# A change to a kernel

A Trainium2 kernel in raw Bass. Each change is traced through the code before it is run; then its result is given, and at the end why.

## The inputs

From the reference program:

~~~python
kernel_name = 'mk_conv_seq_d2_conv_nchw512_0d2925'
_drawn_inputs = setup_inputs
def setup_inputs(seed: int = 0):
    np.random.seed(seed)
    _w = jnp.asarray
    def _rec_inputs():
        import jax
        import jax.numpy as jnp
        _gk = jax.random.key(seed)
        x = 7.22e-05 + 1 * jax.random.normal(jax.random.fold_in(_gk, 1), (4, 512, 64, 64), jnp.float32)
        return x
    x = _rec_inputs()
    def _L0_conv_setup():
        import jax, jax.numpy as jnp
        import numpy as np
        B, C, H, W = (4, 512, 64, 64)
        CI = C // 4
        key = jax.random.key(seed)
        ks = jax.random.split(key, 9)
        s = 1.0 / np.sqrt(C)
        si = 1.0 / np.sqrt(CI)
        return {'x': jax.random.normal(ks[0], (B, C, H, W), dtype=jnp.float32), 'wq': jax.random.uniform(ks[1], (CI, C), jnp.float32, -s, s), 'bq': jax.random.uniform(ks[2], (CI,), jnp.float32, -s, s), 'wk': jax.random.uniform(ks[3], (CI, C), jnp.float32, -s, s), 'bk': jax.random.uniform(ks[4], (CI,), jnp.float32, -s, s), 'wv': jax.random.uniform(ks[5], (CI, C), jnp.float32, -s, s), 'bv': jax.random.uniform(ks[6], (CI,), jnp.float32, -s, s), 'wo': jax.random.uniform(ks[7], (C, CI), jnp.float32, -si, si), 'bo': jax.random.uniform(ks[8], (C,), jnp.float32, -si, si)}
    _L0_conv_all = _L0_conv_setup()
    _L0_conv_in = {k: v for k, v in _L0_conv_all.items() if k in ('wq', 'bq', 'wk', 'bk', 'wv', 'bv', 'wo', 'bo', )}
    del _L0_conv_all
    def _L1_conv_setup():
        import jax, jax.numpy as jnp
        import numpy as np
        CB = 4
        CD = 128
        key = jax.random.key(seed)
        kx, kw = jax.random.split(key)
        x = jax.random.normal(kx, (8, 512, 128, 128), dtype=jnp.float32)
        wc = jax.random.normal(kw, (CB, CD, CD), dtype=jnp.float32) * 0.02
        return {'x': x, 'wc': wc}
    _L1_conv_all = _L1_conv_setup()
    _L1_conv_in = {k: v for k, v in _L1_conv_all.items() if k in ('wc', )}
    del _L1_conv_all
    return {
        "x": x,
        "L0_conv_wq": _L0_conv_in["wq"],
        "L0_conv_bq": _L0_conv_in["bq"],
        "L0_conv_wk": _L0_conv_in["wk"],
        "L0_conv_bk": _L0_conv_in["bk"],
        "L0_conv_wv": _L0_conv_in["wv"],
        "L0_conv_bv": _L0_conv_in["bv"],
        "L0_conv_wo": _L0_conv_in["wo"],
        "L0_conv_bo": _L0_conv_in["bo"],
        "L1_conv_wc": _L1_conv_in["wc"],
    }
def setup_inputs(seed=0):
    import zlib
    import numpy as np
    out = dict(_drawn_inputs(seed))
    spreads = {}
    factors = {'L0_conv_bq': 4.046, 'L0_conv_bk': 8.0, 'L0_conv_bv': 3.607}
    for name, (base, spread) in spreads.items():
        noise = np.random.default_rng([zlib.crc32(name.encode()), seed]).standard_normal(out[name].shape)
        drawn = base * np.exp(spread * noise) if base else spread * noise
        out[name] = jnp.asarray(drawn.astype(out[name].dtype))
    for name, factor in factors.items():
        out[name] = (out[name] * factor).astype(out[name].dtype)
    return out
~~~

## The kernel

This version passes the check below. Parts that the changes do not touch are left out, as marked.

~~~python
import concourse.bass as bass
from concourse import mybir
from contextlib import ExitStack
def attention_conv_kernel(nc: bass.Bass, x: bass.AP, wq: bass.AP, bq: bass.AP, wk: bass.AP,
                          bk: bass.AP, wv: bass.AP, bv: bass.AP, wo: bass.AP, bo: bass.AP,
                          wc: bass.AP, out: bass.AP):
    fp32 = mybir.dt.float32
    fp32r = mybir.dt.float32r
    ALU = mybir.AluOpType
    ACT = mybir.ActivationFunctionType
    AX = mybir.AxisListType
    B, C, H, W = x.shape
    N = H * W
    P = 128
    CT = C // P
    QC = 512
    CHUNKS = N // QC
    PAIRS = N // P // 2
    PT = QC // P
    G = B * CHUNKS
    LAST = PAIRS - 1
    SPLIT = 3
    TILES = SPLIT * CHUNKS
    START = CT
    assert wq.shape[0] == P and wc.shape[1] == P and PAIRS == 2 * CHUNKS and B >= 3 and CT == PT == 4
    x_v = x.rearrange("b (c p) h w -> p b c (h w)", p=P)
    out_v = out.rearrange("b (c p) h w -> p b c (h w)", p=P)
    q_dram = [nc.dram_tensor(f"q_{part}_scratch", [G, P, QC], fp32, kind="Internal").ap()
              for part in ("hi", "lo")]
    k_dram = [nc.dram_tensor(f"k_{part}_scratch", [G, P, QC], fp32, kind="Internal").ap()
              for part in ("hi", "lo")]
    v_dram = [nc.dram_tensor(f"v_{part}_scratch", [G, P, SPLIT * P], fp32, kind="Internal").ap()
              for part in ("hi", "lo")]
    vn_dram = nc.dram_tensor("v_nat_scratch", [G, P, P], fp32, kind="Internal").ap()
    ctx = ExitStack()
    with ctx:
        def sb(name, shape, dt=fp32):
            return ctx.enter_context(nc.sbuf_tensor(name, shape, dt))
        def sem(name):
            return ctx.enter_context(nc.semaphore(name))
        wT_hi = sb("wT_hi", [P, 2, CT, P], fp32r)
        wT_lo = sb("wT_lo", [P, 2, CT, P], fp32r)
        wvT = sb("wvT", [P, CT, P])
        M_sb = sb("M_sb", [P, CT, P])
        woM_hi = sb("woM_hi", [P, CT, P], fp32r)
        woM_lo = sb("woM_lo", [P, CT, P], fp32r)
        bq_c = sb("bq_c", [P, 1])
        bk_c = sb("bk_c", [P, 1])
        bv_c = sb("bv_c", [P, 1])
        bo_c = sb("bo_c", [P, CT])
        y_bias = sb("y_bias", [P, CT])
        ident = sb("ident", [P, P])
        ones = sb("ones", [P, P])
        s_sb = sb("s_sb", [P, PAIRS, 2, QC])
        w_nat = s_sb[:, PAIRS - 2:PAIRS, :, :].rearrange("p a b n -> p (a b) n")
        wo_nat = w_nat[:, 3, :].rearrange("p (g c) -> p g c", g=CT)
        x_last = s_sb[:, 0:2, :, :].rearrange("p a b n -> p (a b) n")
        x_raw = sb("x_raw", [P, CT, QC])
        xs_hi = sb("xs_hi", [P, CT, QC], fp32r)
        xs_lo = sb("xs_lo", [P, CT, QC], fp32r)
# ... lines 61 to 69 left out
        stage_nat = sb("stage_nat", [P, P])
        even_hi = sb("even_hi", [P, 2, QC], fp32r)
        even_lo = sb("even_lo", [P, 2, QC], fp32r)
        odd_hi = sb("odd_hi", [P, QC], fp32r)
        odd_lo = sb("odd_lo", [P, QC], fp32r)
        odd_nat = sb("odd_nat", [P, 2, QC])
        max_sb = sb("max_sb", [P, 2, QC])
        max_col = sb("max_col", [P, PT])
        max_all = sb("max_all", [P, QC])
        sum_sb = sb("sum_sb", [P, QC])
        nat_sum = sb("nat_sum", [P, QC])
        warm = sb("warm", [P, 1])
# ... lines 82 to 84 left out
        def bank(name, shape):
            return ctx.enter_context(nc.psum_tensor(name, shape, fp32))
        s_ps = bank("s_ps", [P, 2, 2, QC])
        p_ps = bank("p_ps", [P, 2, QC])
        pv_ps = bank("pv_ps", [P, QC])
        w_ps = bank("w_ps", [P, QC])
# ... lines 91 to 95 left out
        maxt_ps = s_ps[:, 0, 1, :].rearrange("p (k j) -> p k j", k=PT)
        sumb_ps = s_ps[:, 1, 0, :]
        maxb_ps = s_ps[:, 1, 1, :]
        wqkv_loaded = sem("wqkv_loaded")
        b_loaded = sem("b_loaded")
        w2_loaded = sem("w2_loaded")
        consts_ready = sem("consts_ready")
        ident_zero = sem("ident_zero")
        m_ready = sem("m_ready")
        setup_ps = sem("setup_ps")
        setup_hi = sem("setup_hi")
        setup_saved = sem("setup_saved")
        x0_loaded = [sem(f"x0_loaded{n}") for n in range(CHUNKS)]
        xk_loaded = [sem(f"xk_loaded{c}") for c in range(CT)]
        xy_loaded = [sem(f"xy_loaded{c}") for c in range(CT)]
        x_last_loaded = sem("x_last_loaded")
# ... lines 112 to 118 left out
        xs_hi_done = sem("xs_hi_done")
        xs_lo_done = sem("xs_lo_done")
# ... lines 121 to 145 left out
        natsum_done = sem("natsum_done")
        pv_done = sem("pv_done")
        total_done = sem("total_done")
        sumb_ready = sem("sumb_ready")
        rsum_done = sem("rsum_done")
        a_done = sem("a_done")
        a_hi_done = sem("a_hi_done")
# ... lines 153 to 155 left out
        SETUP_STEPS = 3 + CT + 1
        LOADS2 = 2 + CT
        V_AT = 2
        V_OUT_AT = 5
        K_AT = {7: (0,), 8: (1, 2), 9: (3,)}
        K_OUT_AT = 9
        Q_AT = {11: (0,), 12: (1, 2), 13: (3,)}
        Q_OUT_AT = 13
        Y_LOAD_AT = 10
        A_AT = 3
        Y_LAST_AT = 8
        DVE_SUBS = (2, 4, 6, 10, 12, 14)
        POOL_SUBS = tuple(p for p in range(PAIRS) if p not in DVE_SUBS)
        XS_AT = 5
        NAT_LAG = 3
        def tiles(p):
            i = SPLIT * (p // 2)
            return [(i + 2, 0)] if p % 2 else [(i, 0), (i + 1, 1)]
        block = ctx.enter_context(nc.Block())
        @block.sync
        def _(sp):
            def x_part(n, c):
                return x_v[:, n // CHUNKS, c, (n % CHUNKS) * QC:(n % CHUNKS + 1) * QC]
            def load_first(n):
                sp.dma_start(s_sb[:, 2 * n:2 * n + 2, :, :].rearrange("p a b n -> p (a b) n"),
                             x_v[:, 0, :, n * QC:(n + 1) * QC]).then_inc(x0_loaded[n], 16)
            def spill_q(n):
                sp.wait_ge(q_lo_done, n + 1)
                sp.dma_start(q_dram[0][n], stage_hi[:, :].bitcast(fp32)).then_inc(q_spilled, 16)
                sp.dma_start(q_dram[1][n], stage_lo[:, :].bitcast(fp32)).then_inc(q_spilled, 16)
            def spill_k(n):
                sp.wait_ge(k_lo_done, n + 1)
                sp.dma_start(k_dram[0][n], stage_hi[:, :].bitcast(fp32)).then_inc(k_spilled, 16)
                sp.dma_start(k_dram[1][n], stage_lo[:, :].bitcast(fp32)).then_inc(k_spilled, 16)
            def spill_v(n):
                sp.wait_ge(v_lo_done, n + 1)
                sp.dma_start(v_dram[0][n], stage_hi[:, 0:SPLIT * P].bitcast(fp32)).then_inc(v_spilled, 16)
                sp.dma_start(v_dram[1][n], stage_lo[:, 0:SPLIT * P].bitcast(fp32)).then_inc(v_spilled, 16)
                sp.dma_start(vn_dram[n], stage_nat[:, :]).then_inc(v_spilled, 16)
            def load_q(m):
                sp.wait_ge(q_spilled, 32 * m)
                sp.wait_ge(s_ready, PAIRS * m)
                sp.dma_start(q_hi[:, :].bitcast(fp32), q_dram[0][m]).then_inc(q_loaded, 16)
                sp.dma_start(q_lo[:, :].bitcast(fp32), q_dram[1][m]).then_inc(q_loaded, 16)
            def reload_k(n):
                t = n % CHUNKS
                sp.wait_ge(s_ready, PAIRS * (n - t - 1) + 2 * t + 2)
                sp.wait_ge(k_spilled, 32 * (n - CHUNKS + 1))
                sp.dma_start(k_hi[:, t * QC:(t + 1) * QC].bitcast(fp32), k_dram[0][n]).then_inc(k_loaded[t], 16)
                sp.dma_start(k_lo[:, t * QC:(t + 1) * QC].bitcast(fp32), k_dram[1][n]).then_inc(k_loaded[t], 16)
            def reload_v(n):
                t = n % CHUNKS
                sp.wait_ge(pv_done, PAIRS * (n - t - 1) + 2 * t + 2)
                sp.wait_ge(v_spilled, 48 * (n - CHUNKS + 1))
                part = slice(SPLIT * t, SPLIT * (t + 1))
                sp.dma_start(v_hi[:, part, :].rearrange("p a c -> p (a c)").bitcast(fp32), v_dram[0][n])\
                  .then_inc(v_loaded[t], 16)
                sp.dma_start(v_lo[:, part, :].rearrange("p a c -> p (a c)").bitcast(fp32), v_dram[1][n])\
                  .then_inc(v_loaded[t], 16)
                sp.dma_start(v_nat[:, t, :], vn_dram[n]).then_inc(v_loaded[t], 16)
            def load_xk(g):
                n = g + CHUNKS
                for c in range(CT):
                    if g >= 2:
                        sp.wait_ge(y_stored[c], 16 * (g - 1))
                    elif g == 1:
                        sp.wait_ge(vx_ready, n)
                        sp.wait_ge(xs_lo_done, CT * (n - 1) + c + 1)
                    sp.dma_start(x_raw[:, c, :], x_part(n, c)).then_inc(xk_loaded[c], 16)
            def load_xy(m, project):
                for c in range(CT):
                    if project:
                        n = m + 1 + CHUNKS
                        sp.wait_ge(vx_ready, n + 1)
                        sp.wait_ge(xs_lo_done, CT * n + c + 1)
                    else:
                        sp.wait_ge(y_stored[c], 16 * m)
                    sp.dma_start(x_raw[:, c, :], x_part(m, c)).then_inc(xy_loaded[c], 16)
            def store(m, c, of):
                sp.wait_ge(y_saved, START + CT * m + c + 1)
                sp.dma_start(out_v[:, m // CHUNKS, c, (m % CHUNKS) * QC:(m % CHUNKS + 1) * QC],
                             of[:, c, :]).then_inc(y_stored[c], 16)
            def period(g):
                t = g % CHUNKS
                project = g < G - CHUNKS
                more = g < G - CHUNKS
                n = g + CHUNKS
                if project:
                    load_xk(g)
                for p in range(PAIRS):
                    if g and p == (Y_LOAD_AT if g < G - 1 else 0):
                        load_xy(g - 1, project)
                    if project and p == V_OUT_AT:
                        spill_v(n)
                    if project and p == K_OUT_AT:
                        spill_k(n)
                    if project and p == Q_OUT_AT:
                        spill_q(n)
                    if more and p % 2 and p < LAST and t == CHUNKS - 2:
                        reload_k(g + 2 + p // 2)
                    if more and p == K_OUT_AT and t == CHUNKS - 1:
                        reload_k(g + CHUNKS)
                    if more and p % 2 == 0 and p and t == CHUNKS - 1:
                        reload_v(g + p // 2)
                if g == G - 1:
                    sp.wait_ge(expn_done, CHUNKS * g + 1)
                    sp.dma_start(x_last, x_v[:, g // CHUNKS, :, t * QC:(t + 1) * QC])\
                      .then_inc(x_last_loaded, 16)
                if g:
                    store(g - 1, 0, x_raw)
                if g + 2 < G:
                    load_q(g + 2)
                if g:
                    for c in range(1, CT):
                        store(g - 1, c, x_raw)
                if more and t == CHUNKS - 1:
                    reload_v(g + CHUNKS)
            for i, w in enumerate((wq, wk, wv)):
                sp.dma_start(w_nat[:, i, :], w).then_inc(wqkv_loaded, 16)
            load_first(0)
            for column, bias in ((bq_c, bq), (bk_c, bk), (bv_c, bv)):
                sp.dma_start(column[:, :], bias.rearrange("(p a) -> p a", a=1)).then_inc(b_loaded, 16)
            load_first(1)
            sp.dma_start(wo_nat, wo.rearrange("(g p) c -> p g c", p=P)).then_inc(w2_loaded, 16)
            sp.dma_start(M_sb[:, :, :], wc.rearrange("g j k -> j g k")).then_inc(w2_loaded, 16)
            for i in range(CT):
                sp.dma_start(bo_c[:, i:i + 1], bo[i * P:(i + 1) * P].rearrange("(p a) -> p a", a=1))\
                  .then_inc(w2_loaded, 16)
            for n in range(2, CHUNKS - 1):
                load_first(n)
            for n in range(1, CHUNKS - 1):
                if n == CT + 1:
                    sp.wait_ge(setup_saved, SETUP_STEPS)
                    load_first(CHUNKS - 1)
                spill_q(n)
# ... lines 291 to 297 left out
                sp.wait_ge(y_stored[c], 16 * G)
        @block.tensor
        def _(pe):
            pe.wait_ge(wqkv_loaded, 16 * 3)
            pe.wait_ge(consts_ready, 2)
            for i in range(3):
                if i:
                    pe.wait_ge(setup_saved, i)
                for c in range(CT):
                    mm = pe.transpose(w_ps[:, c * P:(c + 1) * P], w_nat[:, i, c * P:(c + 1) * P],
                                      ident[:, :])
                mm.then_inc(setup_ps, 1)
            pe.wait_ge(setup_saved, 3)
            def second_weights(t):
                if t > CT:
                    return
                pe.wait_ge(m_ready, 1)
                pe.wait_ge(setup_saved, 3 + t)
                if t < CT:
                    pe.matmul(pv_ps[:, 0:P], wo_nat[:, t, :], M_sb[:, t, :], start=True, stop=True)\
                      .then_inc(setup_ps, 1)
                    return
                pe.wait_ge(b_loaded, 16 * 3)
                for i in range(CT):
                    pe.matmul(pv_ps[:, i:i + 1], woM_lo[:, i, :].bitcast(fp32), bv_c[:, :],
                              start=True, stop=False)
                    pe.matmul(pv_ps[:, i:i + 1], woM_hi[:, i, :].bitcast(fp32), bv_c[:, :],
                              start=False, stop=False)
                    mm = pe.matmul(pv_ps[:, i:i + 1], M_sb[:, i, :], bo_c[:, i:i + 1],
                                   start=False, stop=True)
                mm.then_inc(setup_ps, 1)
            def split_product(o, a_lo, a_hi, b_lo, b_hi, start, stop):
                pe.matmul(o, a_lo, b_hi, start=start, stop=False)
                pe.matmul(o, a_hi, b_lo, start=False, stop=False)
                return pe.matmul(o, a_hi, b_hi, start=False, stop=stop)
            def project_k(c, n):
                pe.wait_ge(xs_lo_done, CT * n + c + 1)
                mm = split_product(w_ps[:, :], wT_lo[:, 1, c, :], wT_hi[:, 1, c, :], xs_lo[:, c, :],
                                   xs_hi[:, c, :], start=(c == 0), stop=(c == CT - 1))
                if c == CT - 1:
                    mm.then_inc(kx_ready, 1)
            def project_q(c, n, to):
                pe.wait_ge(xs_lo_done, CT * n + c + 1)
                split_product(to, wT_lo[:, 0, c, :], wT_hi[:, 0, c, :], xs_lo[:, c, :], xs_hi[:, c, :],
                              start=(c == 0), stop=(c == CT - 1)).then_inc(xs_used, 1)
            def project_v(k, of, to):
                for c in range(CT):
                    mm = pe.matmul(to[:, k * P:(k + 1) * P], of[:, c, k * P:(k + 1) * P], wvT[:, c, :],
                                   start=(c == 0), stop=(c == CT - 1))
                if k == PT - 1:
                    mm.then_inc(vx_ready, 1)
            def scores(p, m):
                for h in range(2):
                    keys = slice((2 * p + h) * P, (2 * p + h + 1) * P)
                    mm = split_product(s_ps[:, p % 2, h, :], k_lo[:, keys], k_hi[:, keys],
                                       q_lo[:, :], q_hi[:, :], start=True, stop=True)
                mm.then_inc(s_ready, 1)
# ... lines 355 to 365 left out
            def layer2(c, m, of, to):
                pe.matmul(to, M_sb[:, c, :], of[:, c, :], start=True, stop=False)
                split_product(to, woM_lo[:, c, :], woM_hi[:, c, :], a_lo[:, :], a_hi[:, :],
                              start=False, stop=True).then_inc(y_ready, 1)
            def max_transpose(m):
                pe.wait_ge(max_folded, m + 1)
                for k in range(PT):
                    mm = pe.transpose(maxt_ps[:, k, :], max_sb[:, 0, k * P:(k + 1) * P], ident[:, :])
                mm.then_inc(maxt_ready, 1)
            def broadcast_column(to, column):
                for k in range(PT):
                    mm = pe.matmul(to[:, k * P:(k + 1) * P], column[:, k:k + 1].broadcast_to([P, P]),
                                   ident[:, :], start=True, stop=True)
                return mm
            def max_broadcast(m):
                pe.wait_ge(maxcol_done, m + 1)
                broadcast_column(maxb_ps, max_col).then_inc(maxb_ready, 1)
            def sum_broadcast(g, to=sumb_ps):
                pe.wait_ge(total_done, g + 1)
                pe.matmul(to, ones[:, :], sum_sb[:, :], start=True, stop=True).then_inc(sumb_ready, 1)
            def period(g, first=False, ahead=True, project=True, new_k=None, new_v=None):
                n = g + CHUNKS
                y = not first
# ... lines 389 to 451 left out
            def layer2_x(m, c):
                pe.matmul(y_last_ps[c], M_sb[:, c, :], x_last[:, c, :], start=True, stop=False)
            def last_period(g):
# ... lines 455 to 476 left out
                for c in range(CT):
                    split_product(y_last_ps[c], woM_lo[:, c, :], woM_hi[:, c, :], a_lo[:, :], a_hi[:, :],
                                  start=False, stop=True).then_inc(y_ready, 1)
            for n in range(CHUNKS):
                if n:
                    pe.wait_ge(k_lo_done, n)
                for c in range(CT):
                    project_k(c, n)
                if n < CHUNKS - 1:
                    if n:
                        pe.wait_ge(q_lo_done, n)
                    for c in range(CT):
                        project_q(c, n, p_ps[:, 0, :])
                if n:
                    pe.wait_ge(v_lo_done, n)
                for k in range(PT):
                    project_v(k, s_sb[:, 2 * n:2 * n + 2, :, :].rearrange("p a b n -> p (a b) n"),
                              p_ps[:, 1, :])
                second_weights(n)
                if n:
                    pe.wait_ge(k_lo_done, n)
                    for p in (2 * n - 2, 2 * n - 1):
# ... lines 499 to 525 left out
        def _(act):
            act.sem_inc(y_saved, START)
            def split_x(c, of):
                act.activation(xs_hi[:, c, :], of[:, c, :], ACT.Copy).then_inc(xs_hi_done, 1)
            def keys(n, to):
                act.wait_ge(kx_ready, n + 1)
                act.activation(to, w_ps[:, :], ACT.Identity, bias=bk_c[:, :]).then_inc(k_hi_done, 1)
            def queries(n, of, to):
                act.wait_ge(xs_used, CT * (n + 1))
                act.activation(to, of, ACT.Identity, bias=bq_c[:, :]).then_inc(q_hi_done, 1)
            def new_values(n, of, to, to_nat):
                act.wait_ge(vx_ready, n + 1)
                act.activation(to, of[:, 0:SPLIT * P], ACT.Copy).then_inc(v_hi_done, 1)
                act.activation(to_nat, of[:, SPLIT * P:QC], ACT.Copy).then_inc(v_nat_done, 1)
            def save(p, m):
                act.wait_ge(s_ready, PAIRS * m + p + 1)
                act.activation(s_sb[:, p, :, :], s_ps[:, p % 2, :, :], ACT.Copy).then_inc(s_saved, 1)
            def exp_hi(p, g, first, last=False):
                if p == 0:
                    act.wait_ge(first_sub_done, g + 1)
                if not first or p >= 2:
                    act.wait_ge(pv_done, PAIRS * g + p - 1)
                if p == 0:
                    act.activation(even_hi[:, 0, :], s_sb[:, 0, 0, :], ACT.Exp)
                if last and p in DVE_SUBS:
                    act.wait_ge(dve_sub_done, DVE_SUBS.index(p) + 1)
                elif last:
                    act.wait_ge(sub_done, PAIRS * g + POOL_SUBS.index(p) + 1)
                else:
                    act.wait_ge(sub_done, PAIRS * g + p + 1)
                if p == 0:
                    act.activation(even_hi[:, 1, :], s_sb[:, 0, 1, :], ACT.Exp)
                elif p % 2 == 0:
                    act.activation(even_hi[:, :, :], s_sb[:, p, :, :], ACT.Exp)
                else:
                    act.activation(odd_hi[:, :], s_sb[:, p, 0, :], ACT.Exp)
            def exp_whole(p, g, first):
                for i, h in tiles(p):
                    if not first or i >= 2:
# ... lines 565 to 573 left out
            def layer2(c, m, to, of):
                act.wait_ge(y_ready, CT * m + c + 1)
                act.activation(to[:, c, :], of, ACT.Gelu, bias=y_bias[:, c:c + 1]).then_inc(y_saved, 1)
            def max_copy(m):
                act.wait_ge(maxb_ready, m + 1)
                act.activation(max_all[:, :], maxb_ps, ACT.Copy).then_inc(maxb_saved, 1)
            def split_a(g):
                act.wait_ge(a_done, g + 1)
                act.activation(a_hi[:, :], rsum_all[:, :], ACT.Copy).then_inc(a_hi_done, 1)
            def period(g, first=False, ahead=True, project=True):
                n = g + CHUNKS
                y = not first
                exp_hi(0, g, first, not ahead)
                for p in range(PAIRS):
                    exp_whole(p, g, first)
                    if p == LAST:
                        break
                    if ahead:
                        act.wait_ge(exps_done, TILES * g + tiles(p)[-1][0] + 1)
                        if p % 2:
                            act.wait_ge(expn_done, CHUNKS * g + p // 2 + 1)
                        save(p, g + 1)
                    exp_hi(p + 1, g, first, not ahead)
                    if p == 0 and y:
                        split_a(g - 1)
                    if project and V_AT <= p < V_AT + CT:
                        c = p - V_AT
                        act.wait_ge(xk_loaded[c], 16 * (g + 1))
                        split_x(c, x_raw)
                    if project and p == V_OUT_AT:
                        act.wait_ge(q_spilled, 32 * (n - 1))
                        if y:
                            act.wait_ge(v_spilled, 48 * g)
                        new_values(n, w_ps, stage_hi[:, 0:SPLIT * P], stage_nat[:, :])
                    if project and p == K_OUT_AT:
                        act.wait_ge(v_spilled, 48 * (g + 1))
                        keys(n, stage_hi[:, :])
                    if project and p == Q_OUT_AT:
                        act.wait_ge(k_spilled, 32 * (g + 1))
                        queries(n, w_ps[:, :], stage_hi[:, :])
                if ahead:
                    act.wait_ge(exps_done, TILES * (g + 1))
                    act.wait_ge(expn_done, CHUNKS * (g + 1))
                    save(LAST, g + 1)
                if not ahead:
                    for c in range(CT):
                        layer2(c, g - 1, x_raw, y2_ps[c])
                    return
                if y:
                    for c in range(CT - 1):
                        layer2(c, g - 1, x_raw, y_ps[c])
                max_copy(g + 1)
                if y:
                    layer2(CT - 1, g - 1, x_raw, y_ps[CT - 1])
                act.activation(warm[:, :], ones[:, 0:1], ACT.Exp)
            act.wait_ge(b_loaded, 16 * 3)
            for n in range(CHUNKS):
                x_of = s_sb[:, 2 * n:2 * n + 2, :, :].rearrange("p a b n -> p (a b) n")
                if n == 0:
                    act.wait_ge(x0_loaded[0], 16)
                    for c in range(CT):
                        split_x(c, x_of)
                keys(n, k_hi[:, n * QC:(n + 1) * QC])
                if n == 0:
                    queries(0, p_ps[:, 0, :], q_hi[:, :])
                elif n < CHUNKS - 1:
# ... lines 640 to 642 left out
                if n < CHUNKS - 1:
                    act.wait_ge(x0_loaded[n + 1], 16)
                    for c in range(CT):
                        split_x(c, s_sb[:, 2 * n + 2:2 * n + 4, :, :].rearrange("p a b n -> p (a b) n"))
# ... lines 647 to 665 left out
        @block.gpsimd
        def _(pool):
            pool.memset(ones[:, :], 1.0).then_inc(consts_ready, 1)
            pool.memset(ident[:, :], 0.0).then_inc(ident_zero, 1)
            pool.wait_ge(ident_zero, 1)
            pool.affine_select(out=ident[:, :], in_=ident[:, :], compare_op=ALU.not_equal, fill=1.0,
                               base=0, pattern=[[-1, P]], channel_multiplier=1).then_inc(consts_ready, 1)
            def split_x(c, n, of):
                pool.wait_ge(xs_hi_done, CT * n + c + 1)
                pool.tensor_tensor(xs_lo[:, c, :], of[:, c, :], xs_hi[:, c, :].bitcast(fp32),
                                   ALU.subtract).then_inc(xs_lo_done, 1)
            def split_a(g):
                pool.wait_ge(a_hi_done, g + 1)
                pool.tensor_tensor(a_lo[:, :], rsum_all[:, :], a_hi[:, :].bitcast(fp32),
                                   ALU.subtract).then_inc(a_lo_done, 1)
            def native_sum(p, g):
                k = p // 2
                pool.wait_ge(expn_done, CHUNKS * g + k + 1)
                if k == 0:
                    pool.tensor_tensor(nat_sum[:, :], odd_nat[:, k % 2, :], ones[:, 0:1].broadcast_to([P, QC]), ALU.mult)\
                        .then_inc(natsum_done, 1)
                else:
                    pool.wait_ge(natsum_done, CHUNKS * g + k)
                    pool.tensor_tensor(nat_sum[:, :], odd_nat[:, k % 2, :], nat_sum[:, :], ALU.add)\
                        .then_inc(natsum_done, 1)
            def period(g, first=False, project=True, last=False):
                n = g + CHUNKS
                pool.wait_ge(maxb_saved, g + 1)
                for p in range(PAIRS):
                    if last and p in DVE_SUBS:
                        pass
                    elif p == 0:
                        for h, done in ((0, first_sub_done), (1, sub_done)):
                            pool.tensor_tensor(s_sb[:, 0, h, :], s_sb[:, 0, h, :], max_all[:, :],
                                               ALU.subtract).then_inc(done, 1)
                    else:
                        pool.tensor_tensor(s_sb[:, p, :, :], s_sb[:, p, :, :],
                                           max_all[:, None, :].broadcast_to([P, 2, QC]), ALU.subtract)\
                            .then_inc(sub_done, 1)
                    if p == A_AT and not first:
                        split_a(g - 1)
                    if project and XS_AT <= p < XS_AT + CT:
                        split_x(p - XS_AT, n, x_raw)
                    if p > NAT_LAG and (p - NAT_LAG) % 2:
                        if p - NAT_LAG == 1 and not first:
                            pool.wait_ge(total_done, g)
                        native_sum(p - NAT_LAG, g)
                native_sum(LAST - 2, g)
                native_sum(LAST, g)
            for n in range(CHUNKS):
                for c in range(CT):
                    split_x(c, n, s_sb[:, 2 * n:2 * n + 2, :, :].rearrange("p a b n -> p (a b) n"))
            period(0, first=True)
            with pool.Fori(1, G - CHUNKS) as g:
                period(g)
            with pool.Fori(G - CHUNKS, G - 1) as g:
                period(g, project=False)
            period(G - 1, project=False, last=True)
        @block.vector
        def _(dve):
            dve.wait_ge(consts_ready, 2)
            for i in range(3):
                dve.wait_ge(setup_ps, i + 1)
                if i == 2:
                    dve.tensor_copy(wvT[:, :, :].rearrange("p c o -> p (c o)"), w_ps[:, :])\
                       .then_inc(setup_saved, 1)
                    continue
                hi = wT_hi[:, i, :, :].rearrange("p c o -> p (c o)")
                dve.tensor_copy(hi, w_ps[:, :]).then_inc(setup_hi, 1)
                dve.wait_ge(setup_hi, i + 1)
                dve.tensor_tensor(wT_lo[:, i, :, :].rearrange("p c o -> p (c o)"), w_ps[:, :],
                                  hi.bitcast(fp32), ALU.subtract).then_inc(setup_saved, 1)
            dve.wait_ge(b_loaded, 16 * 3)
            def second_weights(t):
                if t == 0:
                    dve.wait_ge(w2_loaded, 16 * LOADS2)
                    for i in range(CT):
                        add = dve.tensor_tensor(M_sb[:, i, :], M_sb[:, i, :], ident[:, :], ALU.add)
                    add.then_inc(m_ready, 1)
                if t > CT:
                    return
                dve.wait_ge(setup_ps, 4 + t)
                if t == CT:
                    dve.tensor_copy(y_bias[:, :], pv_ps[:, 0:CT]).then_inc(setup_saved, 1)
                    return
                dve.tensor_copy(woM_hi[:, t, :], pv_ps[:, 0:P]).then_inc(setup_hi, 1)
                dve.wait_ge(setup_hi, 3 + t)
                dve.tensor_tensor(woM_lo[:, t, :], pv_ps[:, 0:P], woM_hi[:, t, :].bitcast(fp32),
                                  ALU.subtract).then_inc(setup_saved, 1)
            def keys(n, hi, lo):
                dve.wait_ge(k_hi_done, n + 1)
                dve.scalar_tensor_tensor(out=lo, in0=w_ps[:, :], scalar=bk_c[:, :], in1=hi.bitcast(fp32),
                                         op0=ALU.add, op1=ALU.subtract).then_inc(k_lo_done, 1)
            def queries(n, of, hi, lo):
                dve.wait_ge(q_hi_done, n + 1)
                dve.scalar_tensor_tensor(out=lo, in0=of, scalar=bq_c[:, :], in1=hi.bitcast(fp32),
                                         op0=ALU.add, op1=ALU.subtract).then_inc(q_lo_done, 1)
            def new_values(n, of, hi, lo):
                dve.wait_ge(v_hi_done, n + 1)
                dve.wait_ge(v_nat_done, n + 1)
                dve.tensor_tensor(lo, of[:, 0:SPLIT * P], hi.bitcast(fp32), ALU.subtract)\
                   .then_inc(v_lo_done, 1)
            def running_max(p, m):
                dve.wait_ge(s_saved, PAIRS * m + p + 1)
                if p == 0:
                    dve.tensor_copy(max_sb[:, :, :], s_ps[:, 0, :, :]).then_inc(max_done, 1)
                else:
                    dve.wait_ge(max_done, PAIRS * m + p)
                    dve.tensor_tensor(max_sb[:, :, :], s_ps[:, p % 2, :, :], max_sb[:, :, :], ALU.max)\
                       .then_inc(max_done, 1)
            def fold_max(m):
                dve.wait_ge(max_done, PAIRS * (m + 1))
                dve.tensor_tensor(max_sb[:, 0, :], max_sb[:, 0, :], max_sb[:, 1, :], ALU.max)\
                   .then_inc(max_folded, 1)
            def max_columns(m):
                dve.wait_ge(maxt_ready, m + 1)
                dve.tensor_reduce(max_col[:, :], maxt_ps, AX.X, ALU.max).then_inc(maxcol_done, 1)
            def rest_of_split(p, i, h, g):
                lo, hi = (odd_lo[:, :], odd_hi[:, :]) if p % 2 else (even_lo[:, h, :], even_hi[:, h, :])
                dve.wait_ge(exps_done, TILES * g + i + 1)
                dve.tensor_tensor(lo, p_ps[:, i % 2, :], hi.bitcast(fp32), ALU.subtract)\
                   .then_inc(p_lo_done, 1)
            def running_sum(i, g):
                if i == 0:
                    dve.tensor_copy(sum_sb[:, :], p_ps[:, 0, :]).then_inc(sums_done, 1)
                else:
                    dve.wait_ge(sums_done, TILES * g + i)
                    dve.tensor_tensor(sum_sb[:, :], p_ps[:, i % 2, :], sum_sb[:, :], ALU.add)\
                       .then_inc(sums_done, 1)
            def total(g):
                dve.wait_ge(sums_done, TILES * (g + 1))
                dve.wait_ge(natsum_done, CHUNKS * (g + 1))
                dve.tensor_tensor(sum_sb[:, :], sum_sb[:, :], nat_sum[:, :], ALU.add)\
                   .then_inc(total_done, 1)
            def reciprocal(g, of):
                dve.wait_ge(sumb_ready, g + 1)
                dve.reciprocal(rsum_all[:, :], of).then_inc(rsum_done, 1)
            def normalise(g, first):
                dve.wait_ge(rsum_done, g + 1)
                dve.wait_ge(pv_done, PAIRS * (g + 1))
                dve.tensor_tensor(rsum_all[:, :], pv_ps[:, :], rsum_all[:, :], ALU.mult).then_inc(a_done, 1)
            def subtract(p):
                dve.tensor_tensor(s_sb[:, p, :, :], s_sb[:, p, :, :],
                                  maxb_ps[:, None, :].broadcast_to([P, 2, QC]), ALU.subtract)\
                   .then_inc(dve_sub_done, 1)
            def period(g, first=False, ahead=True, project=True):
                n = g + CHUNKS
                if not ahead:
                    dve.wait_ge(maxb_saved, g + 1)
                for p in range(PAIRS):
                    if not ahead and p + 2 in DVE_SUBS:
                        subtract(p + 2)
                    if p and ahead:
                        running_max(p - 1, g + 1)
                    if project and p - 1 == V_OUT_AT:
                        new_values(n, w_ps, stage_hi[:, 0:SPLIT * P], stage_lo[:, 0:SPLIT * P])
                    if project and p - 1 == K_OUT_AT:
                        keys(n, stage_hi[:, :], stage_lo[:, :])
                    if project and p - 1 == Q_OUT_AT:
                        queries(n, w_ps[:, :], stage_hi[:, :], stage_lo[:, :])
                    for i, h in tiles(p):
                        rest_of_split(p, i, h, g)
                        running_sum(i, g)
                if ahead:
                    running_max(LAST, g + 1)
                    fold_max(g + 1)
                total(g)
                if ahead:
                    max_columns(g + 1)
                if not first:
                    dve.wait_ge(a_lo_done, g)
                reciprocal(g, sumb_ps if ahead else sumb_last_ps)
                normalise(g, first)
            for n in range(CHUNKS):
# ... lines 840 to 844 left out
                part = slice(SPLIT * n, SPLIT * (n + 1))
                new_values(n, p_ps[:, 1, :], v_hi[:, part, :].rearrange("p a c -> p (a c)"),
                           v_lo[:, part, :].rearrange("p a c -> p (a c)"))
                second_weights(n)
                if n:
                    running_max(2 * n - 2, 0)
                    running_max(2 * n - 1, 0)
# ... lines 852 to 865 left out
_INS = ["x", "L0_conv_wq", "L0_conv_bq", "L0_conv_wk", "L0_conv_bk", "L0_conv_wv", "L0_conv_bv",
        "L0_conv_wo", "L0_conv_bo", "L1_conv_wc"]
def kernel(**inputs):
# ... lines 869 to 874 left out
    for name in _INS:
        a = _np.ascontiguousarray(inputs[name])
        arrays[f"in_{name}_dram"] = a
        args.append(nc.dram_tensor(f"in_{name}_dram", a.shape, _mybir.dt.from_np(a.dtype),
                                   kind="ExternalInput").ap())
    shape = tuple(inputs["x"].shape)
    out = nc.dram_tensor("out_dram", shape, _mybir.dt.float32, kind="ExternalOutput").ap()
# ... lines 882 to 885 left out
~~~

## The check

Each version is built for the chip and then run in the instruction-level simulator with its race detector on. The run must end, and the outputs must be finite and agree with the reference within bounds. A version can fail by a data race, a semaphore race, a deadlock, NaN or inf, wrong values, a read of memory that it has not written, or a refusal by the build. The simulator fills memory that was never written with NaN and refuses most reads of bytes that still belong to an earlier tile. The race detector takes semaphore waits and drains, with what follows from them, as order. Queue order serves between TensorE's matmuls and transposes, except in the row-tile case below; on another engine it does not order a compute instruction's write after an earlier compute instruction's read, whatever the distance. It also counts as data races, when nothing orders them, two engines on one PSUM bank and 32-partition quadrant, reads included; two matmuls from different row tiles of one tiling mode into one bank and quadrant; and two Pool instructions in which different Q7 cores both read or both write the same 16 partitions, the cores being counted from each operand's start partition. A wait on an engine's compute instruction covers its earlier compute instructions. Most reads of SBUF or PSUM bytes last written under another tensor's name are refused, padding included.

## Change 1, to the kernel above

~~~diff
--- before.py
+++ after.py
@@ -50,7 +50,8 @@
         bo_c = sb("bo_c", [P, CT])
         y_bias = sb("y_bias", [P, CT])
         ident = sb("ident", [P, P])
-        ones = sb("ones", [P, P])
+        ones = sb("ones", [P, 1])
+        ones_r = sb("ones_r", [P, P], fp32r)
         s_sb = sb("s_sb", [P, PAIRS, 2, QC])
         w_nat = s_sb[:, PAIRS - 2:PAIRS, :, :].rearrange("p a b n -> p (a b) n")
         wo_nat = w_nat[:, 3, :].rearrange("p (g c) -> p g c", g=CT)
@@ -70,6 +71,7 @@
         stage_nat = sb("stage_nat", [P, P])
         even_hi = sb("even_hi", [P, 2, QC], fp32r)
         even_lo = sb("even_lo", [P, 2, QC], fp32r)
+        sum_hi, sum_lo = even_hi[:, 0, :], even_lo[:, 0, :]
         odd_hi = sb("odd_hi", [P, QC], fp32r)
         odd_lo = sb("odd_lo", [P, QC], fp32r)
         odd_nat = sb("odd_nat", [P, 2, QC])
@@ -96,7 +98,7 @@
         maxt_ps = s_ps[:, 0, 1, :].rearrange("p (k j) -> p k j", k=PT)
         sumb_ps = s_ps[:, 1, 0, :]
         maxb_ps = s_ps[:, 1, 1, :]
-        wqkv_loaded = sem("wqkv_loaded")
+        w_loaded = [sem(f"w_loaded{i}") for i in range(3)]
         b_loaded = sem("b_loaded")
         w2_loaded = sem("w2_loaded")
         consts_ready = sem("consts_ready")
@@ -105,6 +107,9 @@
         setup_ps = sem("setup_ps")
         setup_hi = sem("setup_hi")
         setup_saved = sem("setup_saved")
+        x00_loaded = [sem(f"x00_loaded{c}") for c in range(CT)]
+        x0_lo_done = sem("x0_lo_done")
+        x0_lo_pool = sem("x0_lo_pool")
         x0_loaded = [sem(f"x0_loaded{n}") for n in range(CHUNKS)]
         xk_loaded = [sem(f"xk_loaded{c}") for c in range(CT)]
         xy_loaded = [sem(f"xy_loaded{c}") for c in range(CT)]
@@ -146,6 +151,8 @@
         natsum_done = sem("natsum_done")
         pv_done = sem("pv_done")
         total_done = sem("total_done")
+        total_hi_done = sem("total_hi_done")
+        total_lo_done = sem("total_lo_done")
         sumb_ready = sem("sumb_ready")
         rsum_done = sem("rsum_done")
         a_done = sem("a_done")
@@ -242,6 +249,8 @@
                 n = g + CHUNKS
                 if project:
                     load_xk(g)
+                if t == 0 and g:
+                    reload_v(g - 1 + CHUNKS)
                 for p in range(PAIRS):
                     if g and p == (Y_LOAD_AT if g < G - 1 else 0):
                         load_xy(g - 1, project)
@@ -268,12 +277,18 @@
                 if g:
                     for c in range(1, CT):
                         store(g - 1, c, x_raw)
-                if more and t == CHUNKS - 1:
-                    reload_v(g + CHUNKS)
-            for i, w in enumerate((wq, wk, wv)):
-                sp.dma_start(w_nat[:, i, :], w).then_inc(wqkv_loaded, 16)
-            load_first(0)
-            for column, bias in ((bq_c, bq), (bk_c, bk), (bv_c, bv)):
+            def load_weights(i, w):
+                sp.dma_start(w_nat[:, i, :], w).then_inc(w_loaded[i], 16)
+            def load_first_part(c):
+                sp.dma_start(s_sb[:, c // 2, c % 2, :], x_v[:, 0, c, 0:QC]).then_inc(x00_loaded[c], 16)
+            load_weights(1, wk)
+            load_first_part(0)
+            load_first_part(1)
+            load_weights(0, wq)
+            load_first_part(2)
+            load_first_part(3)
+            load_weights(2, wv)
+            for column, bias in ((bk_c, bk), (bq_c, bq), (bv_c, bv)):
                 sp.dma_start(column[:, :], bias.rearrange("(p a) -> p a", a=1)).then_inc(b_loaded, 16)
             load_first(1)
             sp.dma_start(wo_nat, wo.rearrange("(g p) c -> p g c", p=P)).then_inc(w2_loaded, 16)
@@ -298,16 +313,14 @@
                 sp.wait_ge(y_stored[c], 16 * G)
         @block.tensor
         def _(pe):
-            pe.wait_ge(wqkv_loaded, 16 * 3)
-            pe.wait_ge(consts_ready, 2)
-            for i in range(3):
-                if i:
-                    pe.wait_ge(setup_saved, i)
+            for i, to in ((1, w_ps[:, :]), (0, p_ps[:, 0, :]), (2, p_ps[:, 1, :])):
+                pe.wait_ge(w_loaded[i], 16)
+                if i == 1:
+                    pe.wait_ge(consts_ready, 3)
                 for c in range(CT):
-                    mm = pe.transpose(w_ps[:, c * P:(c + 1) * P], w_nat[:, i, c * P:(c + 1) * P],
+                    mm = pe.transpose(to[:, c * P:(c + 1) * P], w_nat[:, i, c * P:(c + 1) * P],
                                       ident[:, :])
                 mm.then_inc(setup_ps, 1)
-            pe.wait_ge(setup_saved, 3)
             def second_weights(t):
                 if t > CT:
                     return
@@ -330,14 +343,25 @@
                 pe.matmul(o, a_lo, b_hi, start=start, stop=False)
                 pe.matmul(o, a_hi, b_lo, start=False, stop=False)
                 return pe.matmul(o, a_hi, b_hi, start=False, stop=stop)
-            def project_k(c, n):
-                pe.wait_ge(xs_lo_done, CT * n + c + 1)
+            def wait_x0(c):
+                if c % 2:
+                    pe.wait_ge(x0_lo_done, c // 2 + 1)
+                else:
+                    pe.wait_ge(x0_lo_pool, c // 2 + 1)
+            def project_k(c, n, start=False):
+                if start:
+                    wait_x0(c)
+                else:
+                    pe.wait_ge(xs_lo_done, CT * n + c + 1)
                 mm = split_product(w_ps[:, :], wT_lo[:, 1, c, :], wT_hi[:, 1, c, :], xs_lo[:, c, :],
                                    xs_hi[:, c, :], start=(c == 0), stop=(c == CT - 1))
                 if c == CT - 1:
                     mm.then_inc(kx_ready, 1)
-            def project_q(c, n, to):
-                pe.wait_ge(xs_lo_done, CT * n + c + 1)
+            def project_q(c, n, to, start=False):
+                if start:
+                    wait_x0(c)
+                else:
+                    pe.wait_ge(xs_lo_done, CT * n + c + 1)
                 split_product(to, wT_lo[:, 0, c, :], wT_hi[:, 0, c, :], xs_lo[:, c, :], xs_hi[:, c, :],
                               start=(c == 0), stop=(c == CT - 1)).then_inc(xs_used, 1)
             def project_v(k, of, to):
@@ -381,8 +405,9 @@
                 pe.wait_ge(maxcol_done, m + 1)
                 broadcast_column(maxb_ps, max_col).then_inc(maxb_ready, 1)
             def sum_broadcast(g, to=sumb_ps):
-                pe.wait_ge(total_done, g + 1)
-                pe.matmul(to, ones[:, :], sum_sb[:, :], start=True, stop=True).then_inc(sumb_ready, 1)
+                pe.wait_ge(total_lo_done, g + 1)
+                pe.matmul(to, ones_r[:, :], sum_lo, start=True, stop=False)
+                pe.matmul(to, ones_r[:, :], sum_hi, start=False, stop=True).then_inc(sumb_ready, 1)
             def period(g, first=False, ahead=True, project=True, new_k=None, new_v=None):
                 n = g + CHUNKS
                 y = not first
@@ -480,19 +505,26 @@
             for n in range(CHUNKS):
                 if n:
                     pe.wait_ge(k_lo_done, n)
+                else:
+                    pe.wait_ge(setup_saved, 1)
                 for c in range(CT):
-                    project_k(c, n)
+                    project_k(c, n, start=(n == 0))
                 if n < CHUNKS - 1:
                     if n:
                         pe.wait_ge(q_lo_done, n)
+                    else:
+                        pe.wait_ge(setup_saved, 2)
                     for c in range(CT):
-                        project_q(c, n, p_ps[:, 0, :])
+                        project_q(c, n, p_ps[:, 0, :], start=(n == 0))
                 if n:
                     pe.wait_ge(v_lo_done, n)
+                else:
+                    pe.wait_ge(setup_saved, 3)
                 for k in range(PT):
                     project_v(k, s_sb[:, 2 * n:2 * n + 2, :, :].rearrange("p a b n -> p (a b) n"),
                               p_ps[:, 1, :])
-                second_weights(n)
+                if n:
+                    second_weights(n - 1)
                 if n:
                     pe.wait_ge(k_lo_done, n)
                     for p in (2 * n - 2, 2 * n - 1):
@@ -546,6 +578,8 @@
                 if not first or p >= 2:
                     act.wait_ge(pv_done, PAIRS * g + p - 1)
                 if p == 0:
+                    if not first:
+                        act.wait_ge(sumb_ready, g)
                     act.activation(even_hi[:, 0, :], s_sb[:, 0, 0, :], ACT.Exp)
                 if last and p in DVE_SUBS:
                     act.wait_ge(dve_sub_done, DVE_SUBS.index(p) + 1)
@@ -625,14 +659,16 @@
                 max_copy(g + 1)
                 if y:
                     layer2(CT - 1, g - 1, x_raw, y_ps[CT - 1])
-                act.activation(warm[:, :], ones[:, 0:1], ACT.Exp)
-            act.wait_ge(b_loaded, 16 * 3)
+                act.activation(warm[:, :], ones[:, :], ACT.Exp)
+            act.wait_ge(consts_ready, 1)
+            act.activation(warm[:, :], ones[:, :], ACT.Exp)
             for n in range(CHUNKS):
                 x_of = s_sb[:, 2 * n:2 * n + 2, :, :].rearrange("p a b n -> p (a b) n")
                 if n == 0:
-                    act.wait_ge(x0_loaded[0], 16)
                     for c in range(CT):
+                        act.wait_ge(x00_loaded[c], 16)
                         split_x(c, x_of)
+                    act.wait_ge(b_loaded, 16 * 3)
                 keys(n, k_hi[:, n * QC:(n + 1) * QC])
                 if n == 0:
                     queries(0, p_ps[:, 0, :], q_hi[:, :])
@@ -666,6 +702,7 @@
         @block.gpsimd
         def _(pool):
             pool.memset(ones[:, :], 1.0).then_inc(consts_ready, 1)
+            pool.memset(ones_r[:, :].bitcast(fp32), 1.0).then_inc(consts_ready, 1)
             pool.memset(ident[:, :], 0.0).then_inc(ident_zero, 1)
             pool.wait_ge(ident_zero, 1)
             pool.affine_select(out=ident[:, :], in_=ident[:, :], compare_op=ALU.not_equal, fill=1.0,
@@ -682,7 +719,7 @@
                 k = p // 2
                 pool.wait_ge(expn_done, CHUNKS * g + k + 1)
                 if k == 0:
-                    pool.tensor_tensor(nat_sum[:, :], odd_nat[:, k % 2, :], ones[:, 0:1].broadcast_to([P, QC]), ALU.mult)\
+                    pool.tensor_tensor(nat_sum[:, :], odd_nat[:, k % 2, :], ones[:, :].broadcast_to([P, QC]), ALU.mult)\
                         .then_inc(natsum_done, 1)
                 else:
                     pool.wait_ge(natsum_done, CHUNKS * g + k)
@@ -712,7 +749,12 @@
                         native_sum(p - NAT_LAG, g)
                 native_sum(LAST - 2, g)
                 native_sum(LAST, g)
-            for n in range(CHUNKS):
+            pool.sem_inc(xs_lo_done, CT)
+            for c in range(0, CT, 2):
+                pool.wait_ge(xs_hi_done, c + 1)
+                pool.tensor_tensor(xs_lo[:, c, :], s_sb[:, c // 2, c % 2, :], xs_hi[:, c, :].bitcast(fp32),
+                                   ALU.subtract).then_inc(x0_lo_pool, 1)
+            for n in range(1, CHUNKS):
                 for c in range(CT):
                     split_x(c, n, s_sb[:, 2 * n:2 * n + 2, :, :].rearrange("p a b n -> p (a b) n"))
             period(0, first=True)
@@ -723,25 +765,32 @@
             period(G - 1, project=False, last=True)
         @block.vector
         def _(dve):
-            dve.wait_ge(consts_ready, 2)
-            for i in range(3):
-                dve.wait_ge(setup_ps, i + 1)
-                if i == 2:
-                    dve.tensor_copy(wvT[:, :, :].rearrange("p c o -> p (c o)"), w_ps[:, :])\
-                       .then_inc(setup_saved, 1)
-                    continue
+            dve.wait_ge(consts_ready, 3)
+            def first_weights(i, of, step):
+                dve.wait_ge(setup_ps, step + 1)
                 hi = wT_hi[:, i, :, :].rearrange("p c o -> p (c o)")
-                dve.tensor_copy(hi, w_ps[:, :]).then_inc(setup_hi, 1)
-                dve.wait_ge(setup_hi, i + 1)
-                dve.tensor_tensor(wT_lo[:, i, :, :].rearrange("p c o -> p (c o)"), w_ps[:, :],
+                dve.tensor_copy(hi, of).then_inc(setup_hi, 1)
+                dve.wait_ge(setup_hi, step + 1)
+                dve.tensor_tensor(wT_lo[:, i, :, :].rearrange("p c o -> p (c o)"), of,
                                   hi.bitcast(fp32), ALU.subtract).then_inc(setup_saved, 1)
+            def split_x0(c):
+                dve.wait_ge(xs_hi_done, c + 1)
+                dve.tensor_tensor(xs_lo[:, c, :], s_sb[:, c // 2, c % 2, :], xs_hi[:, c, :].bitcast(fp32),
+                                  ALU.subtract).then_inc(x0_lo_done, 1)
+            first_weights(1, w_ps[:, :], 0)
+            first_weights(0, p_ps[:, 0, :], 1)
+            split_x0(1)
+            split_x0(3)
+            dve.wait_ge(setup_ps, 3)
+            dve.tensor_copy(wvT[:, :, :].rearrange("p c o -> p (c o)"), p_ps[:, 1, :])\
+               .then_inc(setup_saved, 1)
             dve.wait_ge(b_loaded, 16 * 3)
+            def second_bias():
+                dve.wait_ge(w2_loaded, 16 * LOADS2)
+                for i in range(CT):
+                    add = dve.tensor_tensor(M_sb[:, i, :], M_sb[:, i, :], ident[:, :], ALU.add)
+                add.then_inc(m_ready, 1)
             def second_weights(t):
-                if t == 0:
-                    dve.wait_ge(w2_loaded, 16 * LOADS2)
-                    for i in range(CT):
-                        add = dve.tensor_tensor(M_sb[:, i, :], M_sb[:, i, :], ident[:, :], ALU.add)
-                    add.then_inc(m_ready, 1)
                 if t > CT:
                     return
                 dve.wait_ge(setup_ps, 4 + t)
@@ -797,6 +846,13 @@
                 dve.wait_ge(natsum_done, CHUNKS * (g + 1))
                 dve.tensor_tensor(sum_sb[:, :], sum_sb[:, :], nat_sum[:, :], ALU.add)\
                    .then_inc(total_done, 1)
+            def split_sum(g):
+                dve.wait_ge(total_done, g + 1)
+                dve.wait_ge(pv_done, PAIRS * g + LAST)
+                dve.tensor_copy(sum_hi, sum_sb[:, :]).then_inc(total_hi_done, 1)
+                dve.wait_ge(total_hi_done, g + 1)
+                dve.tensor_tensor(sum_lo, sum_sb[:, :], sum_hi.bitcast(fp32), ALU.subtract)\
+                   .then_inc(total_lo_done, 1)
             def reciprocal(g, of):
                 dve.wait_ge(sumb_ready, g + 1)
                 dve.reciprocal(rsum_all[:, :], of).then_inc(rsum_done, 1)
@@ -832,6 +888,7 @@
                 total(g)
                 if ahead:
                     max_columns(g + 1)
+                split_sum(g)
                 if not first:
                     dve.wait_ge(a_lo_done, g)
                 reciprocal(g, sumb_ps if ahead else sumb_last_ps)
@@ -845,7 +902,10 @@
                 part = slice(SPLIT * n, SPLIT * (n + 1))
                 new_values(n, p_ps[:, 1, :], v_hi[:, part, :].rearrange("p a c -> p (a c)"),
                            v_lo[:, part, :].rearrange("p a c -> p (a c)"))
-                second_weights(n)
+                if n == 0:
+                    second_bias()
+                else:
+                    second_weights(n - 1)
                 if n:
                     running_max(2 * n - 2, 0)
                     running_max(2 * n - 1, 0)
~~~

### Trace

1. Hunks in order.
 - `ones` shrinks to [P,1]; `ones_r` [P,P] fp32r is new. `sum_hi`/`sum_lo` are views of `even_hi[:,0,:]`/`even_lo[:,0,:]`.
 - Semaphores `w_loaded[3]`, `x00_loaded[4]`, `x0_lo_done`, `x0_lo_pool`, `total_hi_done`, `total_lo_done` are new.
 - SP: the last `reload_v` moves to the start of the next period; first loads are reordered and split.
 - PE: weight transposes go to `w_ps`, `p_ps[:,0]`, `p_ps[:,1]`; chunk 0 has new waits; `second_weights(n - 1)`; the sum broadcast becomes two fp32r matmuls.
 - ACT: `sumb_ready` wait in `exp_hi`, early warm Exp, per-part waits, later bias wait.
 - Pool: `ones_r` memset, `sem_inc(xs_lo_done, CT)`, splits of parts 0 and 2.
 - DVE: `first_weights`, `split_x0`, `second_bias`, `split_sum`.

2. Sizes: CHUNKS=8, PAIRS=16, G=32, LAST=15. `ones` drops 508 B per partition and `ones_r` adds 512 B, so growth is 4 B plus any padding. The full total depends on omitted allocations. About ten semaphores are added net; the printed lists stay well below 256.

3. Constants. Pool increments `consts_ready` at `ones`, `ones_r`, `affine_select`: 1, 2, 3. PE and DVE wait for 3. ACT waits for 1 and reads only `ones`. Can another increment meet that wait first? All three come from Pool's queue in order, and the first is the `ones` memset. It closes. The `ones_r` bytes are written under their own name through a bitcast; 1.0 is exact in any rounded form.

4. Weight setup. PE's first transpose increments `setup_ps` to 1 (wk, `w_ps`), then 2 (wq, `p_ps[:,0]`), then 3 (wv, `p_ps[:,1]`). DVE `first_weights(1, w_ps, 0)` waits 1, `setup_hi` becomes 1, `setup_saved` 1. `first_weights(0, ..., 1)` waits 2 and gives 2 and 2. The wvT copy gives `setup_saved` 3. Can PE write a bank while DVE reads it? Each [P,QC] half is one 2 KiB bank. `project_k` on `w_ps` waits `setup_saved` 1, `project_q` on `p_ps[:,0]` waits 2, `project_v` on `p_ps[:,1]` waits 3. Each overwriting matmul follows the final DVE read of its bank, and the weights it needs are written by then.

5. First x chunk. `load_first_part(c)` writes `s_sb[:, c//2, c%2, :]`, which is index c of the "(a b)" view. ACT waits `x00_loaded[c]` and then increments `xs_hi_done` to c+1. Pool splits c=0,2 (`x0_lo_pool` 1,2), DVE c=1,3 (`x0_lo_done` 1,2). `wait_x0`: c=0 pool 1, c=1 DVE 1, c=2 pool 2, c=3 DVE 2. All match. `project_v` reads raw x after these four waits, which carry the loads.

6. Could ACT overwrite `xs_hi` for chunk 1 while DVE or Pool still reads it? `queries(0)` waits `xs_used` 4 and precedes the split of chunk 1; those PE matmuls followed both splitters. Pool's chunk-1 writes wait for `xs_hi_done` 5 and up, so they inherit that. Saving pairs 0 and 1 over the x bytes follows `s_ready`, behind PE's chunk-0 work.

7. `xs_lo_done`. Pool adds 4 by `sem_inc`, then chunk 1 gives 5 to 8. PE for n=1 waits 4+c+1. Could the +4 come late or meet a low wait? It precedes the chunk-1 instructions on Pool's sequencer, and no printed wait below 5 remains. Later totals are unchanged: chunk n ends at 4(n+1).

8. Deadlock in startup. DVE `split_x0(1)` needs ACT, which needs only x loads and `consts_ready`. SP issues these loads with no wait. PE's third transpose set needs `w_loaded[2]` only. `keys(0)` waits `b_loaded` 48, all three increments required. No cycle.

9. Shifted second weights. DVE n=0 runs `second_bias` (`m_ready`); n=1..5 run t=0..4. PE t waits `setup_saved` 3+t; DVE waits `setup_ps` 4+t and `setup_hi` 3+t (two from the first weights plus t+1). t=4 ends with `setup_saved` 8 at n=5. SP waits for 8 before `load_first(7)` and before `spill_q(5)`. Does n=5 need `spill_q(5)`? It needs staging free from q 4, whose spill was issued earlier; chunk 7 is first needed in ACT's n=6 tail, and spill 5 by later staging. Overwriting `s_sb[:,14:16]`, which holds `w_nat`, follows the last transpose and `wo_nat` matmul by `setup_saved` 8.

10. Moved `reload_v`. Old g=7,15,23 with n=g+8 becomes g=8,16,24 with n=g+7: 15, 23, 31. For n=15 the wait is `pv_done` 16·7+16=128 and `v_spilled` 384, both supplied by period 7. For g=24: 384 and 1152, supplied by period 23. It now follows `load_xk(g)`, whose `y_stored` wait at g=8 is 112, from stores m=0..6, already issued in period 7. This needs nothing from the new v tile, which is t=7's and is read late in the period.

11. `split_sum(g)` writes over `even_hi[:,0,:]`. Who still reads it? Pair 14 is the last even pair; `pv_done` 16g+15 means pairs 0..14 are complete (g=0: 15; g=31: 511), consistent with `exp_hi` waiting 16g+p-1 for buffer reuse. DVE's own reads of pair 14's high part feed `p_lo_done` and so PE. Pair 15 uses `odd_*`. `total_done` orders the sum, `total_hi_done` the hi read.

12. Who overwrites next? ACT's `exp_hi(0, g)` waits `sumb_ready` g, meaning the broadcast of g-1 finished; at g=1 it waits 1. That increment sits on the second matmul, covering both reads, and follows `total_lo_done`. `even_lo` is next written by DVE after `reciprocal` waited `sumb_ready`. DVE's next `running_sum(0)` write of `sum_sb` also follows that wait, so its write after read is ordered.

13. Cycle around the sum. DVE order is fold, total, max_columns, split_sum. PE must therefore issue pv of pair 14 and the max transpose before `sum_broadcast`, and the broadcast before the next pair 0 needs exps. The call places in `period` and `last_period` are left out. `max_transpose` itself waits only for `max_folded`, issued before `total` on DVE; `sumb_ps` lies in `s_ps[:,1]`, needed back for the next scores of odd pairs. No printed line produces a cycle; Pool's `natsum_done` comes at period end without waiting on ACT's next exp.

14. Numerics and legality. The stationary and moving operands are both fp32r. hi+lo recovers the fp32 sum closely, times exact 1.0. `start=True` on lo then `start=False` on hi accumulates in one bank with no other group between; the Trainium skill's PSUM page says the first matmul clears the bits over its bank and the next adds. DVE writes `sum_hi` as fp32r like `woM_hi`.

15. Weighing: the riskiest new access is the reuse of `even_hi[:,0,:]` for the sum. It is closed by `dve.wait_ge(pv_done, PAIRS * g + LAST)` before and `act.wait_ge(sumb_ready, g)` after. The remaining doubt is the omitted PE order around `sum_broadcast`, where a wrong order would hang. The forecast is a pass.

Verdict before the run: it passes the check (chance of passing: 88 in 100).

### Result

The version passed the check. It also gave the right result on a Trainium2 chip.

## Why change 1 passed

A near version failed with a semaphore race:

~~~text
SemaphoreRace: Pool (I-7381) increments semaphore 158:xs_lo_done from 2 to 4 and is not ordered after PE (I-1491)'s wait for it >= 1, which can be met by Pool (I-7377) (incremented it to 1) and also by this update: on hardware the wait may pass after either.
~~~

From that version to this one:

~~~diff
--- before.py
+++ after.py
@@ -110,4 +110,5 @@
         x00_loaded = [sem(f"x00_loaded{c}") for c in range(CT)]
         x0_lo_done = sem("x0_lo_done")
+        x0_lo_pool = sem("x0_lo_pool")
         x0_loaded = [sem(f"x0_loaded{n}") for n in range(CHUNKS)]
         xk_loaded = [sem(f"xk_loaded{c}") for c in range(CT)]
@@ -347,5 +348,5 @@
                     pe.wait_ge(x0_lo_done, c // 2 + 1)
                 else:
-                    pe.wait_ge(xs_lo_done, c // 2 + 1)
+                    pe.wait_ge(x0_lo_pool, c // 2 + 1)
             def project_k(c, n, start=False):
                 if start:
@@ -749,8 +750,9 @@
                 native_sum(LAST - 2, g)
                 native_sum(LAST, g)
+            pool.sem_inc(xs_lo_done, CT)
             for c in range(0, CT, 2):
-                split_x(c, 0, s_sb[:, 0:2, :, :].rearrange("p a b n -> p (a b) n"))
-            pool.wait_ge(x0_lo_done, CT // 2)
-            pool.sem_inc(xs_lo_done, CT // 2)
+                pool.wait_ge(xs_hi_done, c + 1)
+                pool.tensor_tensor(xs_lo[:, c, :], s_sb[:, c // 2, c % 2, :], xs_hi[:, c, :].bitcast(fp32),
+                                   ALU.subtract).then_inc(x0_lo_pool, 1)
             for n in range(1, CHUNKS):
                 for c in range(CT):
~~~

The easiest place to break is the constant added to `xs_lo_done` for chunk 0. In the near version Pool's two subtractions raised it to 1 and 2, PE waited on it for `c // 2 + 1`, and Pool then added `CT // 2`. The message names that addition, "from 2 to 4", as not ordered after PE's wait for >= 1. Pool's wait on `x0_lo_done` involved DVE only, so nothing tied the addition to PE having passed or to the completion of Pool's own subtractions.

The deciding rule comes from the message: an increment that could also satisfy an earlier wait must be ordered after it, or after the increments that the wait counted. The Trainium skill's PSUM page shows why this matters, if `sem_inc` is sequencer-only like its semaphore ops: such an increment can fire while the engine instruction before it is in flight. PE could then read an `xs_lo` part still being written (likely; not run on the chip).

Here PE's even parts wait on `x0_lo_pool`, which only the two `tensor_tensor` instructions raise. `pool.sem_inc(xs_lo_done, CT)` comes first and reaches just 4. In the printed code the lowest wait on `xs_lo_done` is `CT * n + c + 1` = 5 at n = 1, c = 0, which still needs the first chunk-1 subtraction.

The trace in hindsight. The forecast was right. Steps 5 and 7 decided it: step 5 pairs each `wait_x0` with its own producer, and step 7 recounts 4 from `sem_inc`, then 5 to 8 for chunk 1, with no printed wait below 5. Step 13 rested on left-out PE call order around `sum_broadcast`; the clean end of the run settles its doubt about a hang. Steps 9 to 11 leaned partly on left-out startup, spill and pair-product lines, and step 2 on unseen allocations; the build and the race check found nothing wrong there. Step 15 ranked the `even_hi` reuse as riskiest, while the near version broke on the count that step 7 had closed.

To carry over. When a change tops up a shared semaphore with a bare `sem_inc` to keep later totals, check that no wait still pending can be met by that top-up in place of an increment that it is meant to count, unless the top-up is ordered after the increments that the wait counts; give the early waits their own semaphore if one can.
